# Temporal convolution branches, attention, and a sigmoid recurrence run in chunks

A Trainium2 kernel in raw Bass, and a series of changes to it. Each change is traced through the code, then its result is given.

The kernel is hand-scheduled on all five engines: `sp` moves data, `pool` prepares the bfloat16 e rows and value tiles, `act` applies activations, `dve` does elementwise work, and `pe` does the matmuls into the eight banks of `ps`. Eight groups are processed in four pairs through convolution, normalisation and projection, then attended one by one in 7 units of score tiles. Key, query and e rows pass through DRAM scratch, guarded by `kq_stored`, `e_stored` and `operands_in`. The last layer is a recurrence over 400 columns, run as 40 chunks of 10 steps: `dve` seeds PSUM slots, `pe` accumulates products onto them, and `act` writes the sigmoid into `yb`. A first sweep starts each chunk from zero, a second starts from the previous chunk's end, and `flag` selects further sweeps if the two disagree. Counted semaphores order the engines against each other.

## The inputs

The reference program's inputs, by name, type and shape:

~~~text
x: float32 [32, 32, 16, 25]
L0_conv_A_learned: float32 [25, 25]
L0_conv_A_flat: float32 [25, 25]
L0_conv_A_intra: float32 [25, 25]
L0_conv_A_inter: float32 [25, 25]
L0_conv_Wgc: float32 [32, 32]
L0_conv_bn_gc: float32 [4, 32]
L0_conv_Wb1: float32 [8, 32]
L0_conv_bn_b1: float32 [4, 8]
L0_conv_Wt1: float32 [8, 8, 5]
L0_conv_bn_t1: float32 [4, 8]
L0_conv_Wb2: float32 [8, 32]
L0_conv_bn_b2: float32 [4, 8]
L0_conv_Wt2: float32 [8, 8, 5]
L0_conv_bn_t2: float32 [4, 8]
L0_conv_Wb3: float32 [8, 32]
L0_conv_bn_b3: float32 [4, 8]
L0_conv_bn_p3: float32 [4, 8]
L0_conv_Wb4: float32 [8, 32]
L0_conv_bn_b4: float32 [4, 8]
L1_attn_rotation_params: float32 [1024]
L1_attn_entangle_params: float32 [1024]
L1_attn_Wq: float32 [32, 32]
L1_attn_Wk: float32 [32, 32]
L1_attn_Wv: float32 [32, 32]
L1_ffn_W: float32 [32, 32]
L1_ffn_V: float32 [32, 32]
L1_ffn_gamma: float32 [32]
L1_ffn_beta: float32 [32]
~~~

## The kernel

This version passes the check below. Parts that the changes do not touch are left out, as marked.

~~~python
from contextlib import ExitStack
import numpy as np
import concourse.bass as bass
from concourse import mybir
F32 = mybir.dt.float32
BF16 = mybir.dt.bfloat16
I32 = mybir.dt.int32
ALU = mybir.AluOpType
ACT = mybir.ActivationFunctionType
B, C, T, V = 32, 32, 16, 25
N = T * V
NB = 4
G = B // NB
PAIRS = G // 2
P = NB * C
BR, CB, K = 4, C // 4, 5
CH = C // 2
TT, MT = 4, 100
OUTER = (-2, -1, 1, 2)
PAD = 4 * V
EPS = 1e-5
L = 10
NC = N // L
BLOCKS = ((0, 1), (1, 4), (4, 7), (7, 10))
COLS = G * NC
HALF = COLS // 2
FULL = N // P
TAIL = N - FULL * P
TILES = NB * FULL + 1
UNITS = (TILES + 1) // 2
ADDS = NB * (FULL - 1)
PROB = TILES * N
RB = 8
TWO_ONES = float(np.frombuffer(np.uint32(0x3F803F80).tobytes(), np.float32)[0])
ARENA = 12600
MEET = (2.0 ** -18) ** 2
COLUMNS = {}
def _place(at, *entries):
    for name, width in entries:
        COLUMNS[name] = (at, width)
        at += width
    return at
LATE_W = _place(0, ("center", P), ("mean", P), ("wT", P), ("w", P), ("vT", P), ("avg4", P), ("tail_ones", P),
                ("mix", P), ("branch", P), ("taps", 2 * P), ("middle", P), ("rotT", P), ("wqT", P), ("entT", P),
                ("wkT", P), ("wvT", P), ("sel", C))
ALL_W = _place(LATE_W, ("al", MT), ("alT", MT), ("intraT", MT), ("interT", MT), ("flatT", MT), ("ident", P),
               ("bn_g", 3), ("bn_b", 3), ("bn_m", 3), ("bn_v", 3), ("keep", 3), ("pass", 3), ("not_first", 1),
               ("third", 1), ("gamma", 1), ("beta", 1), ("eps", 1), ("ones", C))
def build(nc, x_tok, x, consts, out):
    with ExitStack() as ctx:
        def sb(name, shape, dt=F32):
            return ctx.enter_context(nc.sbuf_tensor(name, shape, dt))
        def sem(name):
            return ctx.enter_context(nc.semaphore(name))
        cst = sb("cst", [P, ALL_W])
        def c_(name, rows=P):
            o, w = COLUMNS[name]
            return cst[0:rows, o:o + w]
# ... lines 59 to 72 left out
        ps = ctx.enter_context(nc.psum_tensor("ps", [P, 8, 512], F32))
# ... lines 74 to 78 left out
        def piece(width, dt=F32):
            a = arena[:, cut[0]:cut[0] + width]
            cut[0] += width
            return a if dt == F32 else a.bitcast(dt)
# ... lines 83 to 106 left out
        dka, dqa, dkb, dqb = (nc.dram_tensor(name, [G, P, n * N], BF16, kind="Internal").ap()
                              for name, n in (("dka", 4), ("dqa", 4), ("dkb", 2), ("dqb", 2)))
        de = nc.dram_tensor("de", [PAIRS, P, N], BF16, kind="Internal").ap()
        def col(n, w=1, rows=P):
            return small[0:rows, n:n + w]
# ... lines 112 to 116 left out
        S_GC, S_Z, S_POST = 0, 1, 2
        K_AT, Q_AT = (0, 1, 2), (1, 2, 0)
# ... lines 119 to 129 left out
        (centered, sq_ready, var_done, ln_ready, rstd_ready, xl_ready, kq_done, k1_ready, q1_ready, rk_ready,
         rq_ready, seconds, parts_ready, v_done, v_ready, e_done, es_ready, e_step, e_ready) = (
            sem(n) for n in ("centered", "sq_ready", "var_done", "ln_ready", "rstd_ready", "xl_ready", "kq_done",
                             "k1_ready", "q1_ready", "rk_ready", "rq_ready", "seconds", "parts_ready", "v_done",
                             "v_ready", "e_done", "es_ready", "e_step", "e_ready"))
        (s_done, e1_done, p_ready, part_sum, psum_used, sums_done, vb_ready, pv_done, rden_ready, nrm_ready,
         t1_ready) = (
            sem(n) for n in ("s_done", "e1_done", "p_ready", "part_sum", "psum_used", "sums_done", "vb_ready",
                             "pv_done", "rden_ready", "nrm_ready", "t1_ready"))
        wc_done, wc_ready, centered2, sq2_ready, var2_done, ln2_ready, rs2_ready, wx_done, u2_ready, stat_ready = (
            sem(n) for n in ("wc_done", "wc_ready", "centered2", "sq2_ready", "var2_done", "ln2_ready", "rs2_ready",
                             "wx_done", "u2_ready", "stat_ready"))
        bn_c, bn_pe, bn_act, primed, cmp_c, cmp_pe, flag_ok, added = (
            sem(n) for n in ("bn_c", "bn_pe", "bn_act", "primed", "cmp_c", "cmp_pe", "flag_ok", "added"))
        start_ok = [sem("start_ok0"), sem("start_ok1")]
        seeded = [sem("seeded0"), sem("seeded1")]
        pre = [sem("pre0"), sem("pre1")]
        y_ok = [sem("y_ok0"), sem("y_ok1")]
        CREDIT = 2
        CREDIT1 = 1
        CREDIT_DMA = 16
        OUT_G = 2
        SLOT = HALF
        PRIMED = 3 * SLOT
        PRIME_ORDER = (3, 7, 0, 4, 1, 5, 6, 2)
        LAST_STEP_ADDS = L + 1
        def by_step(t, s):
            return t[:, :, :].rearrange("p g (c s) -> p s (g c)", s=L)[:, bass.ds(s, 1), :].rearrange("p o n -> p (o n)")
        NORM_BANKS = (6, 7)
        LAST_BANKS = {G - 2: (0, 1), G - 1: (2, 3)}
        def step_slot(h, s):
            bank, o = (3, 0) if s == 0 else ((s - 1) // 3, SLOT * ((s - 1) % 3))
            return ps[:, 4 * h + bank, o:o + SLOT]
        def block_of(s):
            return next(n for n, (lo, hi) in enumerate(BLOCKS) if lo <= s < hi)
        def y_half(h, s):
            return yb[:, s, 4 * h:4 * h + 4, :].rearrange("p g c -> p (g c)")
        def apart(eng):
            eng.wait_ge(early_in, 16)
        def tiles(u):
            return 2 * u, min(2 * u + 2, TILES)
        def slot(par, u):
            return (par * UNITS + u) % 2
        ACT_TAPS = (2, 3)
        def tap_input(par, j, k):
            o = PAD + V * OUTER[k] * (j + 1)
            return tap_in[par][j][C * k:C * k + C, :], zp[par][C * j:C * j + C, o:o + N]
        def at(t, g):
            return t[:, bass.ds(g, 1), :].rearrange("p o n -> p (o n)")
        block = ctx.enter_context(nc.Block())
        @block.sync
        def _(sp):
            sp.dma_start(cst[:, LATE_W:], consts[:, LATE_W:]).then_inc(early_in, 16)
            def load_tokens(i):
                sp.dma_start(xks[0:MT], x_tok[2 * i:2 * i + 2].rearrange("g p n -> p g n")).then_inc(x_tok_in, 16)
            def store(i):
                for par in range(2):
                    g = 2 * i + par
                    sp.wait_ge(parts_ready, 2 * g + 2)
                    kpp, qpp = kp[par], qp[par]
                    for scratch, lo, hi, part in (
                            (dka, 0, 2, kpp[:, 0:1].to_broadcast([P, 2, N])),
                            (dka, 2, 4, kpp[:, 1:2].to_broadcast([P, 2, N])),
                            (dqa, 0, 2, qpp[:, 1:3]), (dqa, 2, 4, qpp[:, 1:3]),
                            (dkb, 0, 2, kpp[:, 0:3:2]),
                            (dqb, 0, 2, qpp[:, 0:2])):
                        sp.dma_start(scratch[bass.ds(g, 1), :, N * lo:N * hi].rearrange("o p (s n) -> (o p) s n", n=N),
                                     part).then_inc(kq_stored[par], 16)
                sp.wait_ge(e_ready, i + 1 + CREDIT1)
                sp.dma_start(de[bass.ds(i, 1)].rearrange("o p n -> p (o n)"), ep[:, 2, :]).then_inc(e_stored, 16)
            def load_operands(i, par):
                g = 2 * i + par
                sp.wait_ge(kq_stored[par], 96 * i + 96 + CREDIT_DMA)
                sp.wait_ge(e_stored, 16 * i + 16 + CREDIT_DMA)
                for dst, scratch, n in ((ka, dka, 4), (qa, dqa, 4), (kb, dkb, 2), (qb, dqb, 2)):
                    sp.dma_start(dst[par][0:n * C, :, :], scratch[bass.ds(g, 1)].rearrange(
                        "o (b c) (s n) -> (c s) (o b) n", b=NB, n=N)).then_inc(operands_in[par], 16)
                rows = de[bass.ds(i, 1)].rearrange("o (g h b r) n -> g h r (o b) n", g=2, h=2, b=NB)
                for h, (dst, row) in enumerate(((kb, 2 * C), (qb, 2 * C + 3))):
                    sp.dma_start(dst[par][row:row + 3, :, :], rows[par, h, 0:3]).then_inc(operands_in[par], 16)
            load_tokens(0)
            sp.dma_start(cst[:, 0:LATE_W], consts[:, 0:LATE_W]).then_inc(late_in, 16)
            sp.dma_start(t0[:, :, :], x.rearrange("g p n -> p g n")).then_inc(x_in, 16)
            for s in (*kq_stored, e_stored):
                sp.sem_inc(s, CREDIT_DMA)
            sp.wait_ge(zeroed, 8)
            for h in range(2):
                sp.dma_start(kb[h][67:70, :, :], qb[h][64:67, :, :]).then_inc(one_rows, 16)
            sp.wait_ge(one_rows, 32)
            for i in range(PAIRS - 1):
                sp.wait_ge(v_mixed, 2 * i + 2)
                load_tokens(i + 1)
            store(0)
            for par in range(2):
                load_operands(0, par)
            with sp.Fori(1, PAIRS) as i:
                store(i)
            with sp.Fori(1, PAIRS) as i:
                for par in range(2):
                    sp.wait_ge(s_done, UNITS * (2 * i + par - 1))
                    load_operands(i, par)
            def store_output(sums):
                for h in range(2):
                    sp.wait_ge(added, LAST_STEP_ADDS * (sums - 1) + L + h)
                    for g in range(4 * h, 4 * h + 4, OUT_G):
                        sp.dma_start(out[g:g + OUT_G].rearrange("g p n -> p g n"),
                                     outs[:, g:g + OUT_G, :]).then_inc(out_done, 16)
                sp.wait_ge(out_done, 16 * (G // OUT_G) * sums)
            store_output(1)
            sp.wait_ge(flag_ok, 1)
            with sp.If(sp.value_load(flag[0:1, 0:1], min_val=0, max_val=1) != 0):
                store_output(2)
        @block.gpsimd
        def _(pool):
            fills = [(zp[h][:, o:o + PAD], 0.0) for h in range(2) for o in (0, PAD + N)]
            fills += [(t[h][64:96, :, :].rearrange("p b n -> p (b n)").bitcast(F32), v)
                      for t, v in ((kb, 0.0), (qb, TWO_ONES)) for h in range(2)]
            for n, (t, v) in enumerate(fills):
                if n:
                    pool.wait_ge(zeroed, n)
                nc.gpsimd.memset(t, v).then_inc(zeroed, 1)
            pool.wait_ge(zeroed, len(fills))
            pool.wait_ge(early_in, 16)
            def square_parts(i):
                a, b, f = (ep[:, s, :] for s in range(3))
                pool.wait_ge(es_ready, 2 * i + 2 + CREDIT)
                pool.wait_ge(e_stored, 16 * i + CREDIT_DMA)
                nc.gpsimd.tensor_tensor(a, es, c_("not_first").to_broadcast([P, N]), ALU.mult).then_inc(e_step, 1)
                pool.wait_ge(e_step, 3 * i + 1)
                nc.gpsimd.tensor_tensor(es, es, a, ALU.add).then_inc(e_step, 1)
                pool.wait_ge(e_step, 3 * i + 2)
                nc.gpsimd.tensor_tensor(b, es, c_("third").to_broadcast([P, N]), ALU.mult).then_inc(e_step, 1)
                pool.wait_ge(e_step, 3 * i + 3)
                nc.gpsimd.tensor_tensor(f, es, b, ALU.add).then_inc(e_ready, 1)
            def values(g, par):
                nc.gpsimd.tensor_copy(vb[:, par, 0:P * FULL],
                                      vst[:, bass.ds(g, 1), 0:P * FULL].rearrange("p o n -> p (o n)"))
                nc.gpsimd.tensor_tensor(
                    vb[:, par, P * FULL:].rearrange("p (b c) -> p b c", b=NB),
                    vst[:, bass.ds(g, 1), P * FULL:].to_broadcast([P, NB, C]),
                    c_("tail_ones").rearrange("p (b c) -> p b c", b=NB), ALU.mult).then_inc(vb_ready, 1)
            square_parts(0)
            for par in range(2):
                values(par, par)
            with pool.Fori(1, PAIRS) as i:
                square_parts(i)
            with pool.Fori(0, PAIRS - 1) as i:
                for par in range(2):
                    pool.wait_ge(pv_done, 2 * i + par + 1)
                    apart(pool)
                    values(2 * i + 2 + par, par)
        @block.scalar
        def _(act):
# ... lines 283 to 285 left out
            nc.scalar.activation(t2, c_("alT", MT), ACT.Abs).then_inc(abs_done, 1)
            nc.scalar.activation(bn_ln, c_("bn_v"), ACT.Ln, bias=c_("eps")).then_inc(act_c, 1)
            act.wait_ge(act_c, 1)
            nc.scalar.activation(bn_r, bn_ln, ACT.Exp, scale=-0.5).then_inc(act_c, 1)
            act.wait_ge(dve_c, 1)
            nc.scalar.activation(dln, dmax, ACT.Ln).then_inc(act_c, 1)
            act.wait_ge(act_c, 3)
            nc.scalar.activation(dcol, dln, ACT.Exp, scale=-0.5).then_inc(act_c, 1)
            act.wait_ge(prep_done, 1)
            def y_relu(i):
                for par in range(2):
                    act.wait_ge(mixed, 2 * i + par + 1)
                    nc.scalar.activation(y4[par], ps[:, 2 * par + 1, 0:N], ACT.Relu, bias=bn_h2[:, S_GC:S_GC + 1],
                                         scale=bn_s2[:, S_GC:S_GC + 1]).then_inc(y_ready, 1)
            def branches(i):
                for par in range(2):
# ... lines 302 to 311 left out
            def t_relu(i):
                for par in range(2):
                    g = 2 * i + par
                    act.wait_ge(ts_ready, g + 1)
                    nc.scalar.activation(at(t0, g), ts[par], ACT.Relu,
                                         bias=bn_h2[:, S_POST:S_POST + 1]).then_inc(t0_ready, 1)
            def squares(i):
                for par in range(2):
                    act.wait_ge(centered, 2 * i + par + 1)
                    nc.scalar.activation(sq[par], ps[:, 4 + 2 * par, 0:N], ACT.Square).then_inc(sq_ready, 1)
            def inverse_roots(i):
                for par in range(2):
                    act.wait_ge(var_done, 2 * i + par + 1)
                    nc.scalar.activation(rstd[par], ps[:, 5 + 2 * par, 0:N], ACT.Ln,
                                         bias=c_("eps")).then_inc(ln_ready, 1)
                for par in range(2):
                    act.wait_ge(ln_ready, 2 * i + par + 1)
                    nc.scalar.activation(rstd[par], rstd[par], ACT.Exp, scale=-0.5).then_inc(rstd_ready, 1)
            def kq_firsts(i):
                for par in range(2):
                    g = 2 * i + par
                    act.wait_ge(kq_done, g + 1)
                    act.wait_ge(kq_stored[par], 96 * i + CREDIT_DMA)
                    for parts, slot, s, n, ready in ((kp, K_AT[0], sqk, 4, k1_ready), (qp, Q_AT[0], sqq, 5, q1_ready)):
                        nc.scalar.copy(parts[par][:, slot, :], ps[:, n + 2 * par, 0:N])
                        nc.scalar.activation(s[par], ps[:, n + 2 * par, 0:N], ACT.Square).then_inc(ready, 1)
            def v_and_squares(i):
                for par in range(2):
                    g = 2 * i + par
                    act.wait_ge(v_done, g + 1)
                    nc.scalar.copy(at(vst, g), ps[:, 4 + 2 * par, 0:P * FULL + C]).then_inc(v_ready, 1)
                    act.wait_ge(e_done, g + 1)
                    act.wait_ge(e_ready, i + 1)
                    lo, hi = 2 * C * par, 2 * C * (par + 1)
                    nc.scalar.copy(es[lo:hi], ps[lo:hi, 5 + 2 * par, 0:N]).then_inc(es_ready, 1)
            y_relu(0)
            branches(0)
# ... lines 349 to 357 left out
            def inner(g, par, u):
                act.wait_ge(s_done, UNITS * g + u + 1)
                lo, hi = tiles(u)
                o = 2 * slot(par, u)
                nc.scalar.activation(prob[par][:, lo:hi, :], ps[:, o:o + hi - lo, 0:N], ACT.Exp,
                                     scale=2.0).then_inc(e1_done, 1)
            def outer(g, par, u):
                act.wait_ge(e1_done, UNITS * g + u + 1)
                lo, hi = tiles(u)
                p = prob[par][:, lo:hi, :]
                nc.scalar.activation(p, p, ACT.Exp).then_inc(p_ready, 1)
            def norm2(g, step, banks=NORM_BANKS):
                if step == 0:
                    act.wait_ge(centered2, g + 1)
                    nc.scalar.activation(sq2, ps[:, banks[0], 0:N], ACT.Square).then_inc(sq2_ready, 1)
                elif step == 1:
                    act.wait_ge(var2_done, g + 1)
                    if g > 0:
                        act.wait_ge(u2_ready, g)
                    nc.scalar.activation(rs2, ps[:, banks[0], 0:N], ACT.Ln, bias=c_("eps")).then_inc(ln2_ready, 1)
                else:
                    act.wait_ge(ln2_ready, g + 1)
                    nc.scalar.activation(rs2, rs2, ACT.Exp, scale=-0.5).then_inc(rs2_ready, 1)
            def weights(g, par):
                since = g if isinstance(g, int) else G
                if since > 1:
                    act.wait_ge(pv_done, g - 1)
                for u in range(UNITS):
                    if since == 1 and u == 2:
                        for h in range(2):
                            act.wait_ge(kq_stored[h], 96 * PAIRS + CREDIT_DMA)
                    inner(g, par, u)
                    if u:
                        outer(g, par, u - 1)
                    elif since > 0:
                        outer(g - 1, 1 - par, UNITS - 1)
                    if u in (0, 1) and since > 2:
                        norm2(g - 3, u + 1)
                    if u == 4 and since > 1:
                        norm2(g - 2, 0)
            for step, first, end in ((squares, 0, 2), (inverse_roots, 2, 3), (kq_firsts, 3, 5),
                                     (v_and_squares, 5, UNITS)):
                step(PAIRS - 1)
                for u in range(first, end):
                    inner(0, 0, u)
                    if u:
                        outer(0, 0, u - 1)
            for g in range(1, G):
                weights(g, g % 2)
            outer(G - 1, 1, UNITS - 1)
            for step in range(1, 3):
                norm2(G - 3, step)
            for g in (G - 2, G - 1):
                for step in range(3):
                    norm2(g, step, LAST_BANKS[g])
            act.wait_ge(bn_c, 3)
            nc.scalar.activation(lnv, nvar, ACT.Ln, bias=c_("eps"), scale=-1.0).then_inc(bn_act, 1)
            act.wait_ge(bn_act, 1)
            nc.scalar.activation(rsv, lnv, ACT.Exp, scale=-0.5).then_inc(bn_act, 1)
            nc.scalar.preload_act_table_set("sigmoid_and_others")
            def step(h, s):
                nc.scalar.activation(y_half(h, s + 1), step_slot(h, s), ACT.Sigmoid).then_inc(y_ok[h], 1)
            def steps(base):
                for s in range(L):
                    for h in range(2):
                        act.wait_ge(pre[h], base + s)
                        step(h, s)
            for h in range(2):
                act.wait_ge(seeded[h], 1)
                step(h, 0)
            for s in range(1, L):
                for h in range(2):
                    act.wait_ge(pre[h], s)
                    step(h, s)
            act.wait_ge(cmp_c, 1)
            steps(L)
            act.wait_ge(flag_ok, 1)
            with act.If(act.value_load(flag[0:1, 0:1], min_val=0, max_val=1) != 0):
                with act.Fori(0, NC - 1) as k:
                    steps(2 * L + L * k)
        @block.vector
        def _(dve):
            count = [0]
            def link(ins, s=dve_c, c=count):
                c[0] += 1
                ins.then_inc(s, 1)
                dve.wait_ge(s, c[0])
            dve.wait_ge(early_in, 16)
            dve.wait_ge(abs_done, 1)
# ... lines 447 to 467 left out
            def y_copy(i):
                for par in range(2):
                    dve.wait_ge(v_mixed, 2 * i + par + 1)
                    nc.vector.tensor_copy(y0[par], ps[:, 2 * par, 0:N]).then_inc(y0_ready, 1)
            def tap_inputs(i):
                for par in range(2):
# ... lines 474 to 476 left out
                    nc.vector.tensor_tensor(mx[par][64:96, :], z[64:96, PAD - V:PAD - V + N],
                                            z[64:96, PAD + V:PAD + V + N], ALU.max).then_inc(mx_ready, 1)
                    for j in range(2):
                        for k in range(len(OUTER)):
# ... lines 481 to 484 left out
                    mid = z[64:96, PAD:PAD + N]
                    nc.vector.tensor_tensor(mid, mid, mx[par][64:96, :], ALU.max).then_inc(pooled, 1)
            def add_x(i):
                for par in range(2):
                    dve.wait_ge(tapped, 2 * i + par + 1)
                    nc.vector.scalar_tensor_tensor(out=ts[par], in0=ps[:, 2 * par + 1, 0:N],
                                                   scalar=bn_s2[:, S_POST:S_POST + 1], in1=at(t0, 2 * i + par),
                                                   op0=ALU.mult, op1=ALU.add).then_inc(ts_ready, 1)
            def norm(i):
                for par in range(2):
                    g = 2 * i + par
                    dve.wait_ge(rstd_ready, g + 1)
                    nc.vector.tensor_tensor(xl[par], ps[:, 4 + 2 * par, 0:N], rstd[par],
                                            ALU.mult).then_inc(xl_ready, 1)
# ... lines 499 to 533 left out
            def add_tiles(g, par, u):
                dve.wait_ge(p_ready, UNITS * g + u + 1)
                for t in range(*tiles(u)):
                    b, k = divmod(t, FULL)
# ... lines 538 to 542 left out
                    else:
                        a = dst
                        dve.wait_ge(part_sum, ADDS * g + (FULL - 1) * b + k - 1)
                    nc.vector.tensor_tensor(dst, a, prob[par][:, t, :], ALU.add).then_inc(part_sum, 1)
            def reciprocals(g, first=False):
                dve.wait_ge(sums_done, g + 1)
                if first:
                    for h in range(2):
                        dve.wait_ge(kq_stored[h], 96 * PAIRS + CREDIT_DMA)
                else:
                    dve.wait_ge(nrm_ready, g)
                nc.vector.reciprocal(rden, ps[:, 5, 0:N]).then_inc(rden_ready, 1)
            def quotient(g, first=False):
                dve.wait_ge(pv_done, g + 1)
                dve.wait_ge(rden_ready, g + 1)
                if not first:
                    dve.wait_ge(t1_ready, g)
                nc.vector.tensor_tensor(nrm, ps[:, 4, 0:N], rden, ALU.mult).then_inc(nrm_ready, 1)
            def residual(g):
                dve.wait_ge(nrm_ready, g + 1)
                nc.vector.tensor_tensor(at(t0, g), at(t0, g), nrm, ALU.add).then_inc(t1_ready, 1)
            def project2(g, banks=NORM_BANKS):
                dve.wait_ge(wx_done, g + 1)
                dve.wait_ge(rs2_ready, g + 1)
                nc.vector.tensor_tensor(ul[:, g // 4, :, g % 4, :],
                                        ps[:, banks[1], 0:N].rearrange("p (c s) -> p s c", s=L),
                                        rs2.rearrange("p (c s) -> p s c", s=L), ALU.mult).then_inc(u2_ready, 1)
            def stats(g):
                dve.wait_ge(u2_ready, g + 1)
                nc.vector.bn_stats(stat[:, g, :], ul[:, g // 4, :, g % 4, :]).then_inc(stat_ready, 1)
            def attend(g, par):
                since = g if isinstance(g, int) else G
                if since > 1:
                    dve.wait_ge(psum_used, g - 1)
                for u in range(UNITS - 1):
                    add_tiles(g, par, u)
                    if since > 2 and u == 0:
                        project2(g - 3)
                    if since > 0 and u == 2:
                        reciprocals(g - 1, first=since == 1)
                    if since > 2 and u == 2:
                        stats(g - 3)
                    if since > 0 and u == 4:
                        quotient(g - 1, first=since == 1)
                        residual(g - 1)
            for g in range(G):
                attend(g, g % 2)
            project2(G - 3)
            stats(G - 3)
            reciprocals(G - 1)
            project2(G - 2, LAST_BANKS[G - 2])
            quotient(G - 1)
            residual(G - 1)
            stats(G - 2)
            project2(G - 1, LAST_BANKS[G - 1])
            stats(G - 1)
            bc = [0]
            def blink(ins):
                link(ins, bn_c, bc)
            dve.wait_ge(stat_ready, G)
            blink(nc.vector.bn_aggr(mv, stat[:, :, :].rearrange("p g s -> p (g s)")))
            blink(nc.vector.scalar_tensor_tensor(out=mv[:, 1:2], in0=mv[:, 0:1], scalar=mv[:, 0:1], in1=mv[:, 1:2],
                                                 op0=ALU.mult, op1=ALU.add))
            nc.vector.memset(yb[:, 0, :, :], 0.0)
            dve.wait_ge(bn_pe, 1)
            nc.vector.tensor_copy(tot, ps[:, 2, 0:2]).then_inc(bn_pe, 1)
            dve.wait_ge(bn_pe, 2)
            blink(nc.vector.scalar_tensor_tensor(out=nvar, in0=tot[:, 0:1], scalar=tot[:, 0:1], in1=tot[:, 1:2],
                                                 op0=ALU.mult, op1=ALU.subtract))
            dve.wait_ge(bn_act, 2)
            blink(nc.vector.tensor_tensor(scl, rsv, c_("gamma"), ALU.mult))
            blink(nc.vector.scalar_tensor_tensor(out=nshf, in0=tot[:, 0:1], scalar=scl, in1=c_("beta"),
                                                 op0=ALU.mult, op1=ALU.subtract))
            def seed(h, n):
                lo, hi = BLOCKS[n]
                bank = 4 * h + (3, 0, 1, 2)[n]
                nc.vector.tensor_scalar(ps[:, bank, 0:SLOT * (hi - lo)],
                                        ul[:, h, lo:hi, :, :].rearrange("p s g c -> p (s g c)"),
                                        scl, nshf, ALU.mult, ALU.subtract).then_inc(seeded[h], 1)
            def chain(h, base):
                dve.wait_ge(y_ok[h], base)
                nc.vector.tensor_copy(yb[:, 0, 4 * h:4 * h + 4, 1:NC],
                                      yb[:, L, 4 * h:4 * h + 4, 0:NC - 1]).then_inc(start_ok[h], 1)
            for n in range(len(BLOCKS)):
                for h in range(2):
                    dve.wait_ge(primed, 1 + PRIME_ORDER.index(4 * h + (3, 0, 1, 2)[n]))
                    seed(h, n)
            for n in range(len(BLOCKS) - 1):
                for h in range(2):
                    dve.wait_ge(y_ok[h], BLOCKS[n][1])
                    seed(h, n)
            for h in range(2):
                chain(h, L)
            nc.vector.tensor_copy(ys, yb[:, L, :, :]).then_inc(cmp_c, 1)
            for h in range(2):
                seed(h, len(BLOCKS) - 1)
            def add_residual(base):
                for j in range(L - 1):
                    for h in range(2):
                        dve.wait_ge(y_ok[h], base + j + 1)
                    nc.vector.tensor_tensor(by_step(outs, j), by_step(t0, j),
                                            yb[:, j + 1, :, :].rearrange("p g c -> p (g c)"),
                                            ALU.add).then_inc(added, 1)
                for h in range(2):
                    dve.wait_ge(y_ok[h], base + L)
                    nc.vector.tensor_tensor(by_step(outs[:, 4 * h:4 * h + 4, :], L - 1),
                                            by_step(t0[:, 4 * h:4 * h + 4, :], L - 1),
                                            y_half(h, L), ALU.add).then_inc(added, 1)
            add_residual(L)
            dve.wait_ge(cmp_c, 1)
            nc.vector.tensor_tensor(yd, yb[:, L, :, :], ys, ALU.subtract).then_inc(cmp_c, 1)
            dve.wait_ge(cmp_c, 2)
            nc.vector.tensor_tensor(ys, yd, yd, ALU.mult).then_inc(cmp_c, 1)
            dve.wait_ge(cmp_c, 3)
            nc.vector.tensor_scalar(yd, ys, MEET, None, ALU.is_le, ALU.add, accum_out=okc).then_inc(cmp_c, 1)
            dve.wait_ge(cmp_pe, 1)
            nc.vector.tensor_scalar(flag[0:1, 0:1], ps[0:1, 7, 0:1], float(P * COLS), None,
                                    ALU.not_equal).then_inc(flag_ok, 1)
            dve.wait_ge(flag_ok, 1)
            with dve.If(dve.value_load(flag[0:1, 0:1], min_val=0, max_val=1) != 0):
                dve.wait_ge(primed, len(PRIME_ORDER) + 1)
                with dve.Fori(0, NC - 1) as k:
                    for h in range(2):
                        chain(h, 2 * L + L * k)
                        for n in range(len(BLOCKS)):
                            seed(h, n)
                for h in range(2):
                    dve.wait_ge(y_ok[h], 2 * L + L * (NC - 1))
                dve.wait_ge(out_done, 16 * (G // OUT_G))
                add_residual(2 * L + L * (NC - 2))
        @block.tensor
        def _(pe):
            mm_ = nc.tensor.matmul
            for s in (v_ready, es_ready):
                pe.sem_inc(s, CREDIT)
            pe.sem_inc(e_ready, CREDIT1)
            pe.wait_ge(dve_c, 2)
            mm_(ps[0:MT, 2, 0:MT], t2, dd, start=True, stop=True).then_inc(pe_c, 1)
            pe.wait_ge(dve_c, 3)
# ... lines 682 to 701 left out
            def mix_c(i):
                for par in range(2):
                    pe.wait_ge(y0_ready, 2 * i + par + 1)
                    if not isinstance(i, int):
                        pe.wait_ge(ts_ready, 2 * i + par - 1)
                    mm_(ps[:, 2 * par + 1, 0:N], c_("mix"), y0[par], start=True, stop=True).then_inc(mixed, 1)
            def branches(i):
                for par in range(2):
                    pe.wait_ge(y_ready, 2 * i + par + 1)
                    mm_(ps[:, 2 * par, 0:N], c_("branch"), y4[par], start=True, stop=True).then_inc(branched, 1)
            def taps(i):
                for par in range(2):
# ... lines 714 to 721 left out
                    mm_(ps[:, 2 * par + 1, 0:N], c_("middle"), zp[par][:, PAD:PAD + N],
                        start=False, stop=True).then_inc(tapped, 1)
            def center(i):
                for par in range(2):
                    g = 2 * i + par
                    pe.wait_ge(t0_ready, g + 1)
                    pe.wait_ge(v_ready, g + 1)
                    mm_(ps[:, 4 + 2 * par, 0:N], c_("center"), at(t0, g), start=True, stop=True).then_inc(centered, 1)
            def variance(i):
                for par in range(2):
                    g = 2 * i + par
                    pe.wait_ge(sq_ready, g + 1)
                    pe.wait_ge(es_ready, g + 1)
                    mm_(ps[:, 5 + 2 * par, 0:N], c_("mean"), sq[par], start=True, stop=True).then_inc(var_done, 1)
            def project_kq(i):
                for par in range(2):
                    pe.wait_ge(xl_ready, 2 * i + par + 1)
                    mm_(ps[:, 4 + 2 * par, 0:N], aq[:, 1, :], xl[par], start=True, stop=True)
                    mm_(ps[:, 5 + 2 * par, 0:N], aq[:, 0, :], xl[par], start=True, stop=True).then_inc(kq_done, 1)
# ... lines 741 to 772 left out
            def scores(g, par, u):
                if u >= 2 or not isinstance(g, int) or g > 0:
                    pe.wait_ge(e1_done, UNITS * g + u - 1)
                for t in range(*tiles(u)):
                    bank = 2 * slot(par, u) + t % 2
# ... lines 778 to 781 left out
                    for row, b, o, keys in blocks:
                        for kk, qq, rows, first in ((ka, qa, P, True), (kb, qb, 96, False)):
                            last = mm_(ps[row:row + keys, bank, 0:N],
                                       kk[par][0:rows, b, o:o + keys], qq[par][0:rows, b, :],
                                       start=first, stop=not first, skip_group_check=True)
                last.then_inc(s_done, 1)
            def sums(g, par, first):
                pe.wait_ge(part_sum, ADDS * (g + 1))
                if not first:
                    pe.wait_ge(rden_ready, g)
                for b in range(NB):
                    last = mm_(ps[C * b:C * b + C, 5, 0:N], c_("ones"), psum[:, par, b, :], start=True, stop=False,
                               skip_group_check=True)
                last.then_inc(psum_used, 1)
            def tail_sums(g, par):
                pe.wait_ge(p_ready, UNITS * (g + 1))
                mm_(ps[:, 5, 0:N], c_("tail_ones"), prob[par][:, TILES - 1, :], start=False, stop=True,
                    skip_group_check=True).then_inc(sums_done, 1)
            def products(g, par, k, first):
                if k == 0:
                    pe.wait_ge(vb_ready, g + 1)
                    if not first:
                        pe.wait_ge(nrm_ready, g)
                pe.wait_ge(p_ready, UNITS * g + (TILES - 1 - FULL + k) // 2 + 1)
                if k == FULL:
                    mm_(ps[:, 4, 0:N], vb[:, par, P * k:P * k + P], prob[par][:, TILES - 1, :], start=False, stop=True,
                        skip_group_check=True).then_inc(pv_done, 1)
                    return
                for b in range(NB):
                    mm_(ps[C * b:C * b + C, 4, 0:N], vb[:, par, P * k + C * b:P * k + C * b + C],
                        prob[par][:, FULL * b + k, :], start=(k == 0), stop=False, skip_group_check=True)
            def center2(g, banks=NORM_BANKS):
                pe.wait_ge(t1_ready, g + 1)
                if banks == NORM_BANKS:
                    pe.wait_ge(ln2_ready, g)
                else:
                    pe.wait_ge(e1_done, UNITS * G - 1)
                mm_(ps[:, banks[0], 0:N], c_("center"), t0[:, g, :], start=True, stop=True).then_inc(centered2, 1)
            def project2(g, banks=NORM_BANKS):
                pe.wait_ge(wc_ready, 1)
                if banks == NORM_BANKS:
                    pe.wait_ge(u2_ready, g)
                mm_(ps[:, banks[1], 0:N], wc[:, :], t0[:, g, :], start=True, stop=True).then_inc(wx_done, 1)
            def variance2(g, banks=NORM_BANKS):
                pe.wait_ge(sq2_ready, g + 1)
                mm_(ps[:, banks[0], 0:N], c_("mean"), sq2, start=True, stop=True).then_inc(var2_done, 1)
            PRODUCTS_AT = (1, 2, 4, 5)
            def attend(g, par):
                since = g if isinstance(g, int) else G
                for u in range(UNITS):
                    scores(g, par, u)
                    if since > 0 and u in PRODUCTS_AT:
                        products(g - 1, 1 - par, PRODUCTS_AT.index(u), first=since == 1)
                    if since > 0 and u == 3:
                        sums(g - 1, 1 - par, first=since == 1)
                        tail_sums(g - 1, 1 - par)
                    if since > 1 and u == 4:
                        center2(g - 2)
                    if since > 1 and u == 5:
                        project2(g - 2)
                    if since > 1 and u == 6:
                        variance2(g - 2)
            pe.wait_ge(operands_in[0], 96)
            for step, first, end in ((center, 0, 2), (variance, 2, 3), (project_kq, 3, 5), (project_v, 5, UNITS)):
                step(PAIRS - 1)
                for u in range(first, end):
                    scores(0, 0, u)
            pe.wait_ge(v_ready, G + CREDIT)
            pe.wait_ge(es_ready, G + CREDIT)
            for g in range(1, G):
                pe.wait_ge(operands_in[g % 2], 96 * (g // 2 + 1))
                attend(g, g % 2)
            products(G - 1, 1, 0, False)
            center2(G - 2, LAST_BANKS[G - 2])
            project2(G - 2, LAST_BANKS[G - 2])
            sums(G - 1, 1, False)
            tail_sums(G - 1, 1)
            variance2(G - 2, LAST_BANKS[G - 2])
            for k in range(1, FULL + 1):
                products(G - 1, 1, k, False)
            center2(G - 1, LAST_BANKS[G - 1])
            variance2(G - 1, LAST_BANKS[G - 1])
            project2(G - 1, LAST_BANKS[G - 1])
            def prime(bank):
                mm_(ps[:, bank, 0:PRIMED], ka[0][:, 0, 0:P], ka[0][:, 0:2, :].rearrange("p b n -> p (b n)")[:, 0:PRIMED],
                    start=True, stop=True).then_inc(primed, 1)
            pe.wait_ge(bn_c, 2)
            mm_(ps[:, 2, 0:2], c_("avg4"), mv, start=True, stop=True).then_inc(bn_pe, 1)
            pe.wait_ge(nrm_ready, G)
            for bank in PRIME_ORDER[:-1]:
                prime(bank)
            pe.wait_ge(bn_pe, 2)
            prime(PRIME_ORDER[-1])
            def step(h, s):
                mm_(step_slot(h, s), c_("vT"), y_half(h, s), start=False, stop=True,
                    skip_group_check=True).then_inc(pre[h], 1)
            def steps(sweep):
                for s in range(L):
                    for h in range(2):
                        pe.wait_ge(seeded[h], len(BLOCKS) * sweep + block_of(s) + 1)
                        if s == 0:
                            pe.wait_ge(start_ok[h], sweep)
                        else:
                            pe.wait_ge(y_ok[h], L * sweep + s)
                        step(h, s)
            for s in range(1, L):
                for h in range(2):
                    pe.wait_ge(seeded[h], block_of(s) + 1)
                    pe.wait_ge(y_ok[h], s)
                    step(h, s)
            steps(1)
            pe.wait_ge(cmp_c, 4)
            mm_(ps[0:1, 7, 0:1], okc, c_("ones")[:, 0:1], start=True, stop=True).then_inc(cmp_pe, 1)
            pe.wait_ge(flag_ok, 1)
            with pe.If(pe.value_load(flag[0:1, 0:1], min_val=0, max_val=1) != 0):
                prime(7)
                with pe.Fori(0, NC - 1) as k:
                    steps(k + 2)
def _blocks(a, n):
    r, c = a.shape
    m = np.zeros((n * r, n * c), a.dtype)
    for k in range(n):
        m[k * r:k * r + r, k * c:k * c + c] = a
    return m
def _constants(i):
    f = np.float32
    m = np.zeros((P, ALL_W), f)
    def put(name, a):
        o, w = COLUMNS[name]
        a = np.asarray(a)
        assert a.shape[1] == w, name
        m[0:a.shape[0], o:o + w] = a
# ... lines 914 to 918 left out
    bn[:, :, 0] = np.tile(i["L0_conv_bn_gc"], (1, NB))
    for j, name in enumerate(("bn_b1", "bn_b2", "bn_b3", "bn_b4")):
        bn[:, C * j:C * j + C, 1] = np.tile(i["L0_conv_" + name], (1, NB))
# ... lines 922 to 933 left out
    put("gamma", np.tile(i["L1_ffn_gamma"], NB)[:, None])
    put("beta", np.tile(i["L1_ffn_beta"], NB)[:, None])
# ... lines 936 to 970 left out
    put("avg4", np.tile(np.eye(C, dtype=f) / NB, (NB, NB)))
    return m
def kernel(**inputs):
# ... lines 974 to 981 left out
    args = [nc.dram_tensor(k, a.shape, F32, kind="ExternalInput").ap() for k, a in arrays.items()]
    out = nc.dram_tensor("out", (G, P, N), F32, kind="ExternalOutput").ap()
# ... lines 984 to 987 left out
~~~

## The check

Each version is built for the chip and then run in the instruction-level simulator with its race detector on. The run must end, and the outputs must be finite and agree with the reference within bounds. A version can fail by a data race (a PSUM bank conflict among them), a semaphore race, a deadlock, NaN or inf, wrong values, a read of memory that it has not written, or a refusal by the build. The simulator fills memory that was never written with NaN and refuses most reads of bytes that still belong to an earlier tile.

## Change 1, to the kernel above

~~~diff
--- before.py
+++ after.py
@@ -21,7 +21,8 @@
 EPS = 1e-5
 L = 10
 NC = N // L
-BLOCKS = ((0, 1), (1, 4), (4, 7), (7, 10))
+BLOCKS = ((0, 2), (2, 5), (5, 8), (8, 10))
+SKIP = 1
 COLS = G * NC
 HALF = COLS // 2
 FULL = N // P
@@ -158,8 +159,11 @@
         NORM_BANKS = (6, 7)
         LAST_BANKS = {G - 2: (0, 1), G - 1: (2, 3)}
         def step_slot(h, s):
-            bank, o = (3, 0) if s == 0 else ((s - 1) // 3, SLOT * ((s - 1) % 3))
+            bank, o = (3, SLOT * s) if s < 2 else ((s - 2) // 3, SLOT * ((s - 2) % 3))
             return ps[:, 4 * h + bank, o:o + SLOT]
+        def step_slots(h, lo, hi):
+            bank, o = (3, SLOT * lo) if lo < 2 else ((lo - 2) // 3, 0)
+            return ps[:, 4 * h + bank, o:o + SLOT * (hi - lo)]
         def block_of(s):
             return next(n for n, (lo, hi) in enumerate(BLOCKS) if lo <= s < hi)
         def y_half(h, s):
@@ -424,17 +428,17 @@
                         step(h, s)
             for h in range(2):
                 act.wait_ge(seeded[h], 1)
-                step(h, 0)
-            for s in range(1, L):
+                step(h, SKIP)
+            for s in range(SKIP + 1, L):
                 for h in range(2):
-                    act.wait_ge(pre[h], s)
+                    act.wait_ge(pre[h], s - SKIP)
                     step(h, s)
             act.wait_ge(cmp_c, 1)
-            steps(L)
+            steps(L - SKIP)
             act.wait_ge(flag_ok, 1)
             with act.If(act.value_load(flag[0:1, 0:1], min_val=0, max_val=1) != 0):
                 with act.Fori(0, NC - 1) as k:
-                    steps(2 * L + L * k)
+                    steps(2 * L - SKIP + L * k)
         @block.vector
         def _(dve):
             count = [0]
@@ -613,10 +617,9 @@
             blink(nc.vector.tensor_tensor(scl, rsv, c_("gamma"), ALU.mult))
             blink(nc.vector.scalar_tensor_tensor(out=nshf, in0=tot[:, 0:1], scalar=scl, in1=c_("beta"),
                                                  op0=ALU.mult, op1=ALU.subtract))
-            def seed(h, n):
-                lo, hi = BLOCKS[n]
-                bank = 4 * h + (3, 0, 1, 2)[n]
-                nc.vector.tensor_scalar(ps[:, bank, 0:SLOT * (hi - lo)],
+            def seed(h, n, first=0):
+                lo, hi = max(BLOCKS[n][0], first), BLOCKS[n][1]
+                nc.vector.tensor_scalar(step_slots(h, lo, hi),
                                         ul[:, h, lo:hi, :, :].rearrange("p s g c -> p (s g c)"),
                                         scl, nshf, ALU.mult, ALU.subtract).then_inc(seeded[h], 1)
             def chain(h, base):
@@ -626,13 +629,13 @@
             for n in range(len(BLOCKS)):
                 for h in range(2):
                     dve.wait_ge(primed, 1 + PRIME_ORDER.index(4 * h + (3, 0, 1, 2)[n]))
-                    seed(h, n)
+                    seed(h, n, SKIP)
             for n in range(len(BLOCKS) - 1):
                 for h in range(2):
-                    dve.wait_ge(y_ok[h], BLOCKS[n][1])
+                    dve.wait_ge(y_ok[h], BLOCKS[n][1] - SKIP)
                     seed(h, n)
             for h in range(2):
-                chain(h, L)
+                chain(h, L - SKIP)
             nc.vector.tensor_copy(ys, yb[:, L, :, :]).then_inc(cmp_c, 1)
             for h in range(2):
                 seed(h, len(BLOCKS) - 1)
@@ -648,7 +651,7 @@
                     nc.vector.tensor_tensor(by_step(outs[:, 4 * h:4 * h + 4, :], L - 1),
                                             by_step(t0[:, 4 * h:4 * h + 4, :], L - 1),
                                             y_half(h, L), ALU.add).then_inc(added, 1)
-            add_residual(L)
+            add_residual(L - SKIP)
             dve.wait_ge(cmp_c, 1)
             nc.vector.tensor_tensor(yd, yb[:, L, :, :], ys, ALU.subtract).then_inc(cmp_c, 1)
             dve.wait_ge(cmp_c, 2)
@@ -663,7 +666,7 @@
                 dve.wait_ge(primed, len(PRIME_ORDER) + 1)
                 with dve.Fori(0, NC - 1) as k:
                     for h in range(2):
-                        chain(h, 2 * L + L * k)
+                        chain(h, 2 * L - SKIP + L * k)
                         for n in range(len(BLOCKS)):
                             seed(h, n)
                 for h in range(2):
~~~

The change regroups BLOCKS and the step slots, and starts the first sweep at step SKIP in the scalar and vector blocks. Two things are to be checked: whether the y_ok and pre counts in the tensor block match those act raises and awaits from step SKIP on, and whether the y_ok targets in the branch on flag equal the counts that act's sweeps deliver.

In the first sweep `act` runs `step(h, SKIP)`: it reads `step_slot(h, 1)`, writes `y_half(h, 2)` and makes `y_ok[h]` 1. The loop on `pe` is still `for s in range(1, L)`. At s = 1 it waits for `seeded[h]` >= 1 and `y_ok[h]` >= 1, both of which hold, and `step(h, 1)` multiplies `y_half(h, 1)`, the slice `yb[:, 1, ...]`.

That slice has one writer, `step(h, 0)` on `act`, which now first runs in `steps(L - SKIP)`, behind `act.wait_ge(cmp_c, 1)`. The memset covers only `yb[:, 0, :, :]`. So `pe`'s first recurrence matmul reads part of `yb` that nothing has written. The `pre` counts slip too: `act` passes step 2 on the increment of `pe`'s step 1.

By the end of the branch, `act` has delivered 9 + 10 + 39 * 10 = 409 increments of `y_ok[h]`, while `dve.wait_ge(y_ok[h], 2 * L + L * (NC - 1))` asks for 410. That is a second fault, but it lies behind `flag`, after two whole sweeps, so the unwritten read is met first.

Verdict: it reads memory that it has not written, or goes out of bounds.

Result: the version read memory that it had not written, or went out of bounds.

~~~text
RuntimeError: Attempt to read data for sbuf tensor yb (id: 18) accessed memory that's uninitialized
~~~

## Change 2, to the kernel above

~~~diff
--- before.py
+++ after.py
@@ -21,7 +21,8 @@
 EPS = 1e-5
 L = 10
 NC = N // L
-BLOCKS = ((0, 1), (1, 4), (4, 7), (7, 10))
+BLOCKS = ((0, 2), (2, 5), (5, 8), (8, 10))
+SKIP = 1
 COLS = G * NC
 HALF = COLS // 2
 FULL = N // P
@@ -158,8 +159,11 @@
         NORM_BANKS = (6, 7)
         LAST_BANKS = {G - 2: (0, 1), G - 1: (2, 3)}
         def step_slot(h, s):
-            bank, o = (3, 0) if s == 0 else ((s - 1) // 3, SLOT * ((s - 1) % 3))
+            bank, o = (3, SLOT * s) if s < 2 else ((s - 2) // 3, SLOT * ((s - 2) % 3))
             return ps[:, 4 * h + bank, o:o + SLOT]
+        def step_slots(h, lo, hi):
+            bank, o = (3, SLOT * lo) if lo < 2 else ((lo - 2) // 3, 0)
+            return ps[:, 4 * h + bank, o:o + SLOT * (hi - lo)]
         def block_of(s):
             return next(n for n, (lo, hi) in enumerate(BLOCKS) if lo <= s < hi)
         def y_half(h, s):
@@ -424,17 +428,17 @@
                         step(h, s)
             for h in range(2):
                 act.wait_ge(seeded[h], 1)
-                step(h, 0)
-            for s in range(1, L):
+                step(h, SKIP)
+            for s in range(SKIP + 1, L):
                 for h in range(2):
-                    act.wait_ge(pre[h], s)
+                    act.wait_ge(pre[h], s - SKIP)
                     step(h, s)
             act.wait_ge(cmp_c, 1)
-            steps(L)
+            steps(L - SKIP)
             act.wait_ge(flag_ok, 1)
             with act.If(act.value_load(flag[0:1, 0:1], min_val=0, max_val=1) != 0):
                 with act.Fori(0, NC - 1) as k:
-                    steps(2 * L + L * k)
+                    steps(2 * L - SKIP + L * k)
         @block.vector
         def _(dve):
             count = [0]
@@ -613,10 +617,9 @@
             blink(nc.vector.tensor_tensor(scl, rsv, c_("gamma"), ALU.mult))
             blink(nc.vector.scalar_tensor_tensor(out=nshf, in0=tot[:, 0:1], scalar=scl, in1=c_("beta"),
                                                  op0=ALU.mult, op1=ALU.subtract))
-            def seed(h, n):
-                lo, hi = BLOCKS[n]
-                bank = 4 * h + (3, 0, 1, 2)[n]
-                nc.vector.tensor_scalar(ps[:, bank, 0:SLOT * (hi - lo)],
+            def seed(h, n, first=0):
+                lo, hi = max(BLOCKS[n][0], first), BLOCKS[n][1]
+                nc.vector.tensor_scalar(step_slots(h, lo, hi),
                                         ul[:, h, lo:hi, :, :].rearrange("p s g c -> p (s g c)"),
                                         scl, nshf, ALU.mult, ALU.subtract).then_inc(seeded[h], 1)
             def chain(h, base):
@@ -626,13 +629,13 @@
             for n in range(len(BLOCKS)):
                 for h in range(2):
                     dve.wait_ge(primed, 1 + PRIME_ORDER.index(4 * h + (3, 0, 1, 2)[n]))
-                    seed(h, n)
+                    seed(h, n, SKIP)
             for n in range(len(BLOCKS) - 1):
                 for h in range(2):
-                    dve.wait_ge(y_ok[h], BLOCKS[n][1])
+                    dve.wait_ge(y_ok[h], BLOCKS[n][1] - SKIP)
                     seed(h, n)
             for h in range(2):
-                chain(h, L)
+                chain(h, L - SKIP)
             nc.vector.tensor_copy(ys, yb[:, L, :, :]).then_inc(cmp_c, 1)
             for h in range(2):
                 seed(h, len(BLOCKS) - 1)
@@ -648,7 +651,7 @@
                     nc.vector.tensor_tensor(by_step(outs[:, 4 * h:4 * h + 4, :], L - 1),
                                             by_step(t0[:, 4 * h:4 * h + 4, :], L - 1),
                                             y_half(h, L), ALU.add).then_inc(added, 1)
-            add_residual(L)
+            add_residual(L - SKIP)
             dve.wait_ge(cmp_c, 1)
             nc.vector.tensor_tensor(yd, yb[:, L, :, :], ys, ALU.subtract).then_inc(cmp_c, 1)
             dve.wait_ge(cmp_c, 2)
@@ -663,13 +666,13 @@
                 dve.wait_ge(primed, len(PRIME_ORDER) + 1)
                 with dve.Fori(0, NC - 1) as k:
                     for h in range(2):
-                        chain(h, 2 * L + L * k)
+                        chain(h, 2 * L - SKIP + L * k)
                         for n in range(len(BLOCKS)):
                             seed(h, n)
                 for h in range(2):
-                    dve.wait_ge(y_ok[h], 2 * L + L * (NC - 1))
+                    dve.wait_ge(y_ok[h], 2 * L - SKIP + L * (NC - 1))
                 dve.wait_ge(out_done, 16 * (G // OUT_G))
-                add_residual(2 * L + L * (NC - 2))
+                add_residual(2 * L - SKIP + L * (NC - 2))
         @block.tensor
         def _(pe):
             mm_ = nc.tensor.matmul
@@ -882,12 +885,12 @@
                         if s == 0:
                             pe.wait_ge(start_ok[h], sweep)
                         else:
-                            pe.wait_ge(y_ok[h], L * sweep + s)
+                            pe.wait_ge(y_ok[h], L * sweep - SKIP + s)
                         step(h, s)
-            for s in range(1, L):
+            for s in range(SKIP + 1, L):
                 for h in range(2):
                     pe.wait_ge(seeded[h], block_of(s) + 1)
-                    pe.wait_ge(y_ok[h], s)
+                    pe.wait_ge(y_ok[h], s - SKIP)
                     step(h, s)
             steps(1)
             pe.wait_ge(cmp_c, 4)
~~~

The change regroups BLOCKS and the step slots, starts the first sweep at step SKIP, and lowers y_ok and pre targets by SKIP on three engines. Two things are to be checked: whether every y_ok and pre target names the same step on act, dve and pe in all sweeps, and whether each seed writes its step_slots only after act has read those slots.

In the first sweep `act` runs steps 1 to 9, giving `y_ok[h]` 9; `pe` runs steps 2 to 9, giving `pre[h]` 8. `pe` step s waits for `y_ok` >= s - 1, which is `act`'s step s - 1, and `act` step s waits for `pre` >= s - 1, which is `pe`'s step s. `pe` thus reads `yb` from index 2 on, all written. In the second sweep `act` awaits 9 + s, `pe` awaits 10 - 1 + s, and `chain(h, 9)` awaits the first sweep's end. The branch continues from 19 in tens to 409, which is 9 + 10 + 390. Each target names the same step on all three engines. The second sweep still runs every step and `flag` still compares the two ends, so the skipped step 0 changes the starts the second sweep is given; chunk 0, whose start stays zero, is right after it, and the branch's 39 sweeps carry that on to chunk 39.

`step_slots` puts steps 0 and 1 in bank 3, 2 to 4 in bank 0, 5 to 7 in bank 1, and 8 and 9 in bank 2, as `step_slot` does. Reseeding blocks 0, 1 and 2 waits for `y_ok` 1, 4 and 7, when `act` has finished steps 1, 4 and 7, the last of each block. Block 3 follows both `chain` waits for 9. In the branch, `chain` awaits a whole sweep before any `seed`. No slot is overwritten unread.

Verdict: it passes the check.

Result: the version passed the check.

## Change 3, on top of change 2

~~~diff
--- before.py
+++ after.py
@@ -140,6 +140,7 @@
         wc_done, wc_ready, centered2, sq2_ready, var2_done, ln2_ready, rs2_ready, wx_done, u2_ready, stat_ready = (
             sem(n) for n in ("wc_done", "wc_ready", "centered2", "sq2_ready", "var2_done", "ln2_ready", "rs2_ready",
                              "wx_done", "u2_ready", "stat_ready"))
+        log_ready = sem("log_ready")
         bn_c, bn_pe, bn_act, primed, cmp_c, cmp_pe, flag_ok, added = (
             sem(n) for n in ("bn_c", "bn_pe", "bn_act", "primed", "cmp_c", "cmp_pe", "flag_ok", "added"))
         start_ok = [sem("start_ok0"), sem("start_ok1")]
@@ -199,6 +200,7 @@
                             (dqb, 0, 2, qpp[:, 0:2])):
                         sp.dma_start(scratch[bass.ds(g, 1), :, N * lo:N * hi].rearrange("o p (s n) -> (o p) s n", n=N),
                                      part).then_inc(kq_stored[par], 16)
+            def store_e(i):
                 sp.wait_ge(e_ready, i + 1 + CREDIT1)
                 sp.dma_start(de[bass.ds(i, 1)].rearrange("o p n -> p (o n)"), ep[:, 2, :]).then_inc(e_stored, 16)
             def load_operands(i, par):
@@ -223,15 +225,22 @@
             for i in range(PAIRS - 1):
                 sp.wait_ge(v_mixed, 2 * i + 2)
                 load_tokens(i + 1)
-            store(0)
-            for par in range(2):
-                load_operands(0, par)
-            with sp.Fori(1, PAIRS) as i:
+            def load_next(i, par):
+                sp.wait_ge(s_done, UNITS * (2 * i + par - 1))
+                load_operands(i, par)
+            for i in range(PAIRS - 1):
                 store(i)
-            with sp.Fori(1, PAIRS) as i:
-                for par in range(2):
-                    sp.wait_ge(s_done, UNITS * (2 * i + par - 1))
-                    load_operands(i, par)
+                store_e(i)
+                if i == 0:
+                    for par in range(2):
+                        load_operands(0, par)
+            store(PAIRS - 1)
+            load_next(1, 0)
+            store_e(PAIRS - 1)
+            load_next(1, 1)
+            for i in range(2, PAIRS):
+                for par in range(2):
+                    load_next(i, par)
             def store_output(sums):
                 for h in range(2):
                     sp.wait_ge(added, LAST_STEP_ADDS * (sums - 1) + L + h)
@@ -382,6 +391,12 @@
                 else:
                     act.wait_ge(ln2_ready, g + 1)
                     nc.scalar.activation(rs2, rs2, ACT.Exp, scale=-0.5).then_inc(rs2_ready, 1)
+            def last_reciprocals():
+                act.wait_ge(sums_done, G)
+                act.wait_ge(nrm_ready, G - 1)
+                nc.scalar.activation(rden, ps[:, 5, 0:N], ACT.Ln).then_inc(log_ready, 1)
+                act.wait_ge(log_ready, 1)
+                nc.scalar.activation(rden, rden, ACT.Exp, scale=-1.0).then_inc(rden_ready, 1)
             def weights(g, par):
                 since = g if isinstance(g, int) else G
                 if since > 1:
@@ -411,9 +426,12 @@
             outer(G - 1, 1, UNITS - 1)
             for step in range(1, 3):
                 norm2(G - 3, step)
-            for g in (G - 2, G - 1):
-                for step in range(3):
-                    norm2(g, step, LAST_BANKS[g])
+            norm2(G - 2, 0, LAST_BANKS[G - 2])
+            last_reciprocals()
+            for step in range(1, 3):
+                norm2(G - 2, step, LAST_BANKS[G - 2])
+            for step in range(3):
+                norm2(G - 1, step, LAST_BANKS[G - 1])
             act.wait_ge(bn_c, 3)
             nc.scalar.activation(lnv, nvar, ACT.Ln, bias=c_("eps"), scale=-1.0).then_inc(bn_act, 1)
             act.wait_ge(bn_act, 1)
@@ -584,19 +602,19 @@
                         project2(g - 3)
                     if since > 0 and u == 2:
                         reciprocals(g - 1, first=since == 1)
-                    if since > 2 and u == 2:
+                    if since > 2 and u == 2 and g < G - 1:
                         stats(g - 3)
-                    if since > 0 and u == 4:
+                    if since > 0 and u == (4 if g < G - 1 else 2):
                         quotient(g - 1, first=since == 1)
                         residual(g - 1)
             for g in range(G):
                 attend(g, g % 2)
             project2(G - 3)
+            stats(G - 4)
             stats(G - 3)
-            reciprocals(G - 1)
-            project2(G - 2, LAST_BANKS[G - 2])
             quotient(G - 1)
             residual(G - 1)
+            project2(G - 2, LAST_BANKS[G - 2])
             stats(G - 2)
             project2(G - 1, LAST_BANKS[G - 1])
             stats(G - 1)
@@ -854,14 +872,15 @@
             for g in range(1, G):
                 pe.wait_ge(operands_in[g % 2], 96 * (g // 2 + 1))
                 attend(g, g % 2)
-            products(G - 1, 1, 0, False)
+            for k in range(2):
+                products(G - 1, 1, k, False)
             center2(G - 2, LAST_BANKS[G - 2])
-            project2(G - 2, LAST_BANKS[G - 2])
             sums(G - 1, 1, False)
             tail_sums(G - 1, 1)
+            for k in range(2, FULL + 1):
+                products(G - 1, 1, k, False)
             variance2(G - 2, LAST_BANKS[G - 2])
-            for k in range(1, FULL + 1):
-                products(G - 1, 1, k, False)
+            project2(G - 2, LAST_BANKS[G - 2])
             center2(G - 1, LAST_BANKS[G - 1])
             variance2(G - 1, LAST_BANKS[G - 1])
             project2(G - 1, LAST_BANKS[G - 1])
~~~

The change reorders stores and loads on sp, computes the last rden on act through Ln and Exp, and reorders the final stats, quotient, products and projections. Two things are to be checked: whether the reordered waits on sp, pe, act and dve form no cycle, and whether last_reciprocals writes rden only after dve's previous quotient has read it and bank 5 holds complete sums.

On `sp`, `store_e(3)` serves only `load_operands(3, par)`, so placing it after `load_next(1, 0)` withholds nothing that `s_done` 7 needs. On `dve`, `quotient(6)` at u = 2 awaits `pv_done` 7, which `pe` raises at u = 5 of `attend(7)`; up to there `pe` needs `part_sum` 56 and `e1_done` 53, neither from later tile additions. `residual(6)` frees `center2(6)`, which frees `norm2(6, 0)` on `act`. Then `part_sum` 64 and `p_ready` 56 give `sums_done` 8, `last_reciprocals` gives `rden_ready` 8, and products 2 and 3 give `pv_done` 8 for `quotient(7)`. `norm2(6, 1)` needs `u2_ready` 6 from `project2(5)`, ahead of `quotient(7)` on `dve`. No wait points backwards. `stats(4)` runs once, so `stat_ready` reaches 8 after eight calls.

`last_reciprocals` waits for `nrm_ready` 7, raised by `quotient(6)`, the previous reader of `rden`. `sums_done` 8 is attached to the last matmul of these sums into bank 5; the Trainium skill's "TensorE: Matmul & The Clock Gate" states that matmuls complete in program order, so the sums are complete. `log_ready` separates Ln from Exp. The sums add Exp results, so Ln gets positive input, and Exp with `scale=-1.0` gives their reciprocal.

Verdict: it passes the check.

Result: the version passed the check.

## Change 4, on top of change 2

~~~diff
--- before.py
+++ after.py
@@ -651,7 +651,7 @@
                     nc.vector.tensor_tensor(by_step(outs[:, 4 * h:4 * h + 4, :], L - 1),
                                             by_step(t0[:, 4 * h:4 * h + 4, :], L - 1),
                                             y_half(h, L), ALU.add).then_inc(added, 1)
-            add_residual(L - SKIP)
+            add_residual(L)
             dve.wait_ge(cmp_c, 1)
             nc.vector.tensor_tensor(yd, yb[:, L, :, :], ys, ALU.subtract).then_inc(cmp_c, 1)
             dve.wait_ge(cmp_c, 2)
~~~

The change raises by SKIP the base that the first add_residual call uses for its y_ok waits. Two things are to be checked: whether act's first two sweeps raise y_ok[h] to base + L before anything depends on flag_ok, and whether each wait in add_residual holds dve until the second sweep has written the yb step that the addition reads.

Before `flag_ok`, `act` runs steps 1 to 9 and then the ten steps of `steps(L - SKIP)`, so `y_ok[h]` reaches 9 + 10 = 19. Its next line is `act.wait_ge(flag_ok, 1)`, and any further increment lies inside the branch behind it. `add_residual(L)` has base 10: its loop over j waits for 11 to 19, which are reached, and then `dve.wait_ge(y_ok[h], base + L)` asks for 20 at h = 0.

`dve` stops there with `y_ok[0]` at 19. `flag_ok` has a single source, the `nc.vector.tensor_scalar` into `flag`, which stands after `add_residual` in `dve`'s own stream. So `act` waits for `flag_ok` 1 from `dve`, and `dve` waits for the twentieth `y_ok[0]` from `act`. The circle is closed before any branch decision exists.

On the reads, the second sweep writes `yb` step j + 1 when `y_ok` reaches 10 + j, and the loop waits for 11 + j. Each of those waits holds `dve` one increment too long, so no addition reads early. The order is safe; only the last target cannot be met, and the kernel deadlocks.

Verdict: it deadlocks.

Result: the version deadlocked.

~~~text
DeadlockException: Deadlock detected!
simulate(): machine quiescent with 15 timeline(s) still parked — deadlock:
  Core 0: ACT waits for DVE, DVE waits for ACT.
  The program has branches, so an instruction said to be still to come may never run.
  Core 0: ACT is stuck at I-921 (TensorLoad, kernel.py:439): flag_ok (Sem177) is 0 and must be >= 1. DVE I-1546 (TensorScalarPtr, kernel.py:662) would add 1, but comes 5 instructions after I-1536, where DVE is stuck.
  Core 0: DVE is stuck at I-1536 (TensorTensor, kernel.py:651): y_ok0 (Sem185) is 19 and must be >= 20. ACT I-941 (Activation, kernel.py:423) would add 1, but comes 7 instructions after I-921, where ACT is stuck; 9 more instructions would add to it.
  Core 0: 
~~~
